# Re-homing the staging buffers of the one-hot tables, with three whole-table lookups instead of four and earlier index prefetch

A Trainium2 kernel in raw Bass, reviewed for correctness before it was run.

## The reference

~~~python
import numpy as np
import jax
import jax.numpy as jnp
def _softmax(x, axis=-1):
    return jax.nn.softmax(x, axis=axis)
def _gelu(x):
    return jax.nn.gelu(x, approximate=True)
def _silu(x):
    return jax.nn.silu(x)
def _sigmoid(x):
    return jax.nn.sigmoid(x)
def _layernorm(x, axis=-1, eps=1e-05):
    m = jnp.mean(x, axis=axis, keepdims=True)
    v = jnp.var(x, axis=axis, keepdims=True)
    return (x - m) / jnp.sqrt(v + eps)
def _scatter_add(tgt, idx, src, axis=0):
    return tgt.at[idx].add(src)
def _segment_sum(src, seg, n):
    return jax.ops.segment_sum(src, seg, n)
kernel_name = 'mk_dlrm_tower_d1_rec_r8_31a26a'
def setup_inputs(seed: int=0):
    np.random.seed(seed)
    _w = jnp.asarray
    def _rec_inputs():
        import jax
        import jax.numpy as jnp
        _tk = jax.random.key(seed)
        ids = jnp.stack([jax.random.randint(jax.random.fold_in(_tk, 200 + f), (2048,), 0, v, jnp.int32) for f, v in enumerate([12500, 12500, 1000, 1250, 12500, 12500, 1000, 1000, 1250, 12500, 1000, 125000, 12500, 12500, 1250, 12500, 1000, 12500, 1250, 1000, 1000, 1000, 1000, 1000, 1000, 1000])], axis=1)
        tbl_0 = 0.05 * jax.random.normal(jax.random.fold_in(_tk, 500 + 0), (12500, 128), jnp.float32)
        tbl_1 = 0.05 * jax.random.normal(jax.random.fold_in(_tk, 500 + 1), (12500, 128), jnp.float32)
        tbl_2 = 0.05 * jax.random.normal(jax.random.fold_in(_tk, 500 + 2), (1000, 128), jnp.float32)
        tbl_3 = 0.05 * jax.random.normal(jax.random.fold_in(_tk, 500 + 3), (1250, 128), jnp.float32)
        tbl_4 = 0.05 * jax.random.normal(jax.random.fold_in(_tk, 500 + 4), (12500, 128), jnp.float32)
        tbl_5 = 0.05 * jax.random.normal(jax.random.fold_in(_tk, 500 + 5), (12500, 128), jnp.float32)
        tbl_6 = 0.05 * jax.random.normal(jax.random.fold_in(_tk, 500 + 6), (1000, 128), jnp.float32)
        tbl_7 = 0.05 * jax.random.normal(jax.random.fold_in(_tk, 500 + 7), (1000, 128), jnp.float32)
        tbl_8 = 0.05 * jax.random.normal(jax.random.fold_in(_tk, 500 + 8), (1250, 128), jnp.float32)
        tbl_9 = 0.05 * jax.random.normal(jax.random.fold_in(_tk, 500 + 9), (12500, 128), jnp.float32)
        tbl_10 = 0.05 * jax.random.normal(jax.random.fold_in(_tk, 500 + 10), (1000, 128), jnp.float32)
        tbl_11 = 0.05 * jax.random.normal(jax.random.fold_in(_tk, 500 + 11), (125000, 128), jnp.float32)
        tbl_12 = 0.05 * jax.random.normal(jax.random.fold_in(_tk, 500 + 12), (12500, 128), jnp.float32)
        tbl_13 = 0.05 * jax.random.normal(jax.random.fold_in(_tk, 500 + 13), (12500, 128), jnp.float32)
        tbl_14 = 0.05 * jax.random.normal(jax.random.fold_in(_tk, 500 + 14), (1250, 128), jnp.float32)
        tbl_15 = 0.05 * jax.random.normal(jax.random.fold_in(_tk, 500 + 15), (12500, 128), jnp.float32)
        tbl_16 = 0.05 * jax.random.normal(jax.random.fold_in(_tk, 500 + 16), (1000, 128), jnp.float32)
        tbl_17 = 0.05 * jax.random.normal(jax.random.fold_in(_tk, 500 + 17), (12500, 128), jnp.float32)
        tbl_18 = 0.05 * jax.random.normal(jax.random.fold_in(_tk, 500 + 18), (1250, 128), jnp.float32)
        tbl_19 = 0.05 * jax.random.normal(jax.random.fold_in(_tk, 500 + 19), (1000, 128), jnp.float32)
        tbl_20 = 0.05 * jax.random.normal(jax.random.fold_in(_tk, 500 + 20), (1000, 128), jnp.float32)
        tbl_21 = 0.05 * jax.random.normal(jax.random.fold_in(_tk, 500 + 21), (1000, 128), jnp.float32)
        tbl_22 = 0.05 * jax.random.normal(jax.random.fold_in(_tk, 500 + 22), (1000, 128), jnp.float32)
        tbl_23 = 0.05 * jax.random.normal(jax.random.fold_in(_tk, 500 + 23), (1000, 128), jnp.float32)
        tbl_24 = 0.05 * jax.random.normal(jax.random.fold_in(_tk, 500 + 24), (1000, 128), jnp.float32)
        tbl_25 = 0.05 * jax.random.normal(jax.random.fold_in(_tk, 500 + 25), (1000, 128), jnp.float32)
        _rk = jax.random.fold_in(_tk, 7)
        r_dense = -0.000520686 + 1.00062 * jax.random.normal(jax.random.fold_in(_rk, 101), (2048, 128), jnp.float32)
        W_top1 = 0.0456912 * jax.random.normal(jax.random.fold_in(_tk, 801), (479, 512), jnp.float32)
        W_top2 = 0.0441942 * jax.random.normal(jax.random.fold_in(_tk, 802), (512, 256), jnp.float32)
        W_top3 = 0.0625 * jax.random.normal(jax.random.fold_in(_tk, 803), (256, 1), jnp.float32)
        b_top1 = jnp.zeros((512,), jnp.float32)
        b_top2 = jnp.zeros((256,), jnp.float32)
        return (r_dense, ids, tbl_0, tbl_1, tbl_2, tbl_3, tbl_4, tbl_5, tbl_6, tbl_7, tbl_8, tbl_9, tbl_10, tbl_11, tbl_12, tbl_13, tbl_14, tbl_15, tbl_16, tbl_17, tbl_18, tbl_19, tbl_20, tbl_21, tbl_22, tbl_23, tbl_24, tbl_25, W_top1, b_top1, W_top2, b_top2, W_top3)
    r_dense, ids, tbl_0, tbl_1, tbl_2, tbl_3, tbl_4, tbl_5, tbl_6, tbl_7, tbl_8, tbl_9, tbl_10, tbl_11, tbl_12, tbl_13, tbl_14, tbl_15, tbl_16, tbl_17, tbl_18, tbl_19, tbl_20, tbl_21, tbl_22, tbl_23, tbl_24, tbl_25, W_top1, b_top1, W_top2, b_top2, W_top3 = _rec_inputs()
    def _L0_rec_setup():
        import jax, jax.numpy as jnp
        import numpy as np
        B, NUM_EMBS, D = (2048, 26, 128)
        key = jax.random.key(seed)
        k1, k2 = jax.random.split(key)
        dense = jax.random.normal(k1, (B, D), dtype=jnp.float32)
        embs = jax.random.normal(k2, (B, NUM_EMBS, D), dtype=jnp.float32)
        return {'dense': dense, 'embs': embs}
    _L0_rec_all = _L0_rec_setup()
    _L0_rec_in = {k: v for k, v in _L0_rec_all.items() if k in ()}
    del _L0_rec_all
    return {'r_dense': r_dense, 'ids': ids, 'tbl_0': tbl_0, 'tbl_1': tbl_1, 'tbl_2': tbl_2, 'tbl_3': tbl_3, 'tbl_4': tbl_4, 'tbl_5': tbl_5, 'tbl_6': tbl_6, 'tbl_7': tbl_7, 'tbl_8': tbl_8, 'tbl_9': tbl_9, 'tbl_10': tbl_10, 'tbl_11': tbl_11, 'tbl_12': tbl_12, 'tbl_13': tbl_13, 'tbl_14': tbl_14, 'tbl_15': tbl_15, 'tbl_16': tbl_16, 'tbl_17': tbl_17, 'tbl_18': tbl_18, 'tbl_19': tbl_19, 'tbl_20': tbl_20, 'tbl_21': tbl_21, 'tbl_22': tbl_22, 'tbl_23': tbl_23, 'tbl_24': tbl_24, 'tbl_25': tbl_25, 'W_top1': W_top1, 'b_top1': b_top1, 'W_top2': W_top2, 'b_top2': b_top2, 'W_top3': W_top3}
def reference(r_dense, ids, tbl_0, tbl_1, tbl_2, tbl_3, tbl_4, tbl_5, tbl_6, tbl_7, tbl_8, tbl_9, tbl_10, tbl_11, tbl_12, tbl_13, tbl_14, tbl_15, tbl_16, tbl_17, tbl_18, tbl_19, tbl_20, tbl_21, tbl_22, tbl_23, tbl_24, tbl_25, W_top1, b_top1, W_top2, b_top2, W_top3):
    import jax
    import jax.numpy as jnp
    def _L0_rec_ref(dense, embs):
        import jax, jax.numpy as jnp
        import numpy as np
        B, NUM_EMBS, D = (2048, 26, 128)
        T = jnp.concatenate([dense[:, None, :], embs], axis=1)
        N = T.shape[1]
        Z = jnp.einsum('bnd,bmd->bnm', T, T)
        iu0, iu1 = jnp.triu_indices(N, k=1)
        return Z[:, iu0, iu1]
    e = jnp.stack([tbl_0[ids[:, 0]], tbl_1[ids[:, 1]], tbl_2[ids[:, 2]], tbl_3[ids[:, 3]], tbl_4[ids[:, 4]], tbl_5[ids[:, 5]], tbl_6[ids[:, 6]], tbl_7[ids[:, 7]], tbl_8[ids[:, 8]], tbl_9[ids[:, 9]], tbl_10[ids[:, 10]], tbl_11[ids[:, 11]], tbl_12[ids[:, 12]], tbl_13[ids[:, 13]], tbl_14[ids[:, 14]], tbl_15[ids[:, 15]], tbl_16[ids[:, 16]], tbl_17[ids[:, 17]], tbl_18[ids[:, 18]], tbl_19[ids[:, 19]], tbl_20[ids[:, 20]], tbl_21[ids[:, 21]], tbl_22[ids[:, 22]], tbl_23[ids[:, 23]], tbl_24[ids[:, 24]], tbl_25[ids[:, 25]]], axis=1)
    z = _L0_rec_ref(r_dense, e)
    z = z.reshape(z.shape[0], -1)
    h = jnp.concatenate([z, r_dense], axis=1)
    h = jnp.maximum(h @ W_top1 + b_top1, 0.0)
    h = jnp.maximum(h @ W_top2 + b_top2, 0.0)
    y = h @ W_top3
    return y
_drawn_inputs = setup_inputs
def setup_inputs(seed=0):
    import zlib
    import numpy as np
    out = dict(_drawn_inputs(seed))
    spreads = {'b_top1': (0.0, 0.1), 'b_top2': (0.0, 0.1)}
    factors = {}
    for name, (base, spread) in spreads.items():
        noise = np.random.default_rng([zlib.crc32(name.encode()), seed]).standard_normal(out[name].shape)
        drawn = base * np.exp(spread * noise) if base else spread * noise
        out[name] = jnp.asarray(drawn.astype(out[name].dtype))
    for name, factor in factors.items():
        out[name] = (out[name] * factor).astype(out[name].dtype)
    return out
~~~

## The kernel before

This version deadlocked:

~~~text
DeadlockException: Deadlock detected!
simulate(): machine quiescent with 6 timeline(s) still parked — deadlock:
  core 0 I-125: parked on SemWait { wait: SyncWait { sync_type: semaphore, id: 151, ant_name: Some("lo_ready"), wait_mode: sem_ge_imm, wait_value: Some(8), wait_reg: None }, receive_overhead_ns: 0 }
  core 0 I-1348: parked on SemWait { wait: SyncWait { sync_type: semaphore, id: 155, ant_name: Some("look_free"), wait_mode: sem_ge_imm, wait_value: Some(18), wait_reg: None }, receive_overhead_ns: 7 }
  core 0 I-1351: parked on DeviceAcquire { device: Engine { engine: DVE, component: WAIT_STAGE }, role: OTHER, parts: DeviceParts { mask: 65535, mode: 0 } }
  core 0 I-2240: parked on SemWait { wait: SyncWait { sync_type: semaphore, id: 115, ant_name: Some("ids_near_landed0"), wait_mode: sem_ge_imm, wait_value: Some(16), wait_reg: None }, receive_overhead_ns: 4 }
  core 0 I-3038: parked on SemWait { wait: SyncWait { sync_type: semaphore, id: 155, ant_name: Some("look_free"), wait_mode: sem_ge_imm, wait_value: Some(15), wait_reg: None }, receive_overhead_ns: 12 }
  core 0 I-501: parked on SemWait { wait: SyncWait { sync_type: semaphore, id: 154, ant_name: Some("turned"), wait_mode: sem_ge_imm, wait_value: Some(11), wait_reg: None }, receive_overhead_ns: 8 }
  Core 0: ACT waits for SP, SP waits for DVE, DVE waits for ACT.
[cut]
~~~

Parts that the change does not touch are left out, as marked.

~~~python
from contextlib import ExitStack
import concourse.bass as bass
from concourse import mybir
F32 = mybir.dt.float32
F32R = mybir.dt.float32r
F16 = mybir.dt.float16
I32 = mybir.dt.int32
U32 = mybir.dt.uint32
ALU = mybir.AluOpType
ACT = mybir.ActivationFunctionType
P = 128
ONEHOT = 10
RING = 4
MAX_ROUND = 4
LOW_BITS = 12
BLOCKS = 4
def plan(table_rows):
    nt = len(table_rows)
    least = min(table_rows)
    small = [f for f in range(nt) if table_rows[f] == least]
    first = ONEHOT - 7
    onehot = sorted(small[-7:] + small[:first])
    runs = []
    for n in range(nt + 1):
        if n - 1 in onehot:
            continue
        if runs and runs[-1][-1] == n - 1 and len(runs[-1]) < MAX_ROUND:
            runs[-1].append(n)
        else:
            runs.append([n])
    return onehot, runs[1:] + runs[:1]
def pair_weight_pieces(nv, half, per_chunk):
    def triu(n, m):
        return n * nv - n * (n + 1) // 2 + m - n - 1
    pieces = []
    for m in range(nv - 1):
        pieces.append((triu(m, m + 1), min(half, nv - 1 - m), m // per_chunk, m % per_chunk * half, 1))
    for n in range(half):
        pieces.append((triu(n, nv - half + n), 1, (nv - 1) // per_chunk, (nv - 1) % per_chunk * half + n, 1))
        m = nv - half + n
        while m < nv - 1:
            cnt = min(nv - 1 - m, per_chunk - m % per_chunk)
            pieces.append((triu(n, m + 1), cnt, m // per_chunk, m % per_chunk * half + n + nv - m - 1, half - 1))
            m += cnt
    return pieces
def dlrm_tower(nc, r_dense, ids, tables, W1, b1, W2, b2, W3, out):
    B, NT = ids.shape
    D = r_dense.shape[1]
    F1, F2 = W1.shape[1], W2.shape[1]
    NV = NT + 1
    HALF = (NV - 1) // 2
    PAIRS = NV * HALF
    TILES = B // P
    UNITS = TILES // 2
    END = UNITS - 1
    Q = 2 * P
    NJ, NI = 4, P // 4
    PER = NI // BLOCKS
    F1C, F2C = F1 // P, F2 // P
    PC = -(-PAIRS // P)
    MC = NV // PC
    KP = MC * HALF
    K = ONEHOT
    LOOKS_FIRST = ((1, 0), (3, 2), (5, 4), (7, 6), (8,), (9,))
    LOOKS = ((0, 2), (4, 6), (8, 9), (1, 3), (5,), (7,))
    WHOLE = (1, 3, 5, 7)
    IDS_PLACE = 7
    onehot, rounds = plan([t.shape[0] for t in tables])
    NR = len(rounds)
    flat = [n for r in rounds for n in r]
    place = {n: i for i, n in enumerate(flat)}
    dense_round = [r for r in range(NR) if 0 in rounds[r]][0]
    V = tables[onehot[0]].shape[0]
    CH = 8
    VP = V // CH
    VP16 = VP // 16 * 16
    assert VP * CH == V and VP <= P and V <= 2048 and D == P and F1C == 4 and F2C == 2 and K % 2 == 0
    assert NV % 2 == 1 and MC * PC == NV and KP <= P and 2 * PER * NV <= 512 and dense_round == NR - 1
    w1_pieces = pair_weight_pieces(NV, HALF, MC)
    STORED = 16 * NJ
    SHUFFLED = 16 * (PC + 1)
    WEIGHTS = 16 * (len(w1_pieces) + 5)
    dots = nc.dram_tensor("dots", (2, NV, NV, Q), F32, kind="Internal").ap()
    dots_last = nc.dram_tensor("dots_last", (2, NV, NV, P), F32, kind="Internal").ap()
    ids_rows = nc.dram_tensor("ids_rows", (UNITS, K, Q), F16, kind="Internal").ap()
    with ExitStack() as ctx:
        def sb(name, shape, dt):
            return ctx.enter_context(nc.sbuf_tensor(name, shape, dt))
        def psum(name, shape, dt):
            return ctx.enter_context(nc.psum_tensor(name, shape, dt))
        def sem(name):
            return ctx.enter_context(nc.semaphore(name))
        T = sb("T", [P, 3, P, NV], F32)
        tab_hi = sb("tab_hi", [P, K, CH, D], F32R)
        tab_lo = sb("tab_lo", [P, K, CH, D], F32R)
        hot = sb("hot", [P, 2, CH, Q], F32R)
        rows = sb("rows", [P, 2, len(flat), D], F32)
        gram = sb("gram", [P, 2, NV, Q // NJ], F32)
        pairs = sb("pairs", [P, 2, PC, Q], F32)
        dense = sb("dense", [P, 2, Q], F32)
        w1 = sb("w1", [P, PC + 1, F1], F32)
        w2 = sb("w2", [P, F1C, F2], F32)
        w3 = sb("w3", [P, F2C], F32)
        bias1 = sb("bias1", [P, F1C], F32)
        bias2 = sb("bias2", [P, F2C], F32)
        h1 = sb("h1", [P, F1C, Q], F32)
        h2 = sb("h2", [P, F2C, 2, P], F32)
        y = sb("y", [P, TILES], F32)
        ids_all = sb("ids_all", [P, TILES, NT], I32)
        ids_first = sb("ids_first", [P, NT], I32)
        ids_near = sb("ids_near", [P, 2, K, Q], F16)
        ident = sb("ident", [P, P], F32)
        minus_row = sb("minus_row", [P, 1], F32)
        spare = T[:, 2].rearrange("p q n -> p (q n)")
        ids_hot = spare[:, 2 * CH * D:2 * CH * D + K * (TILES - 1) + P]
        ident_half = spare[0:K, 5 * CH * D // 2:5 * CH * D // 2 + P * K // 2].bitcast(F16).rearrange("p (k o) -> p k o", k=K)
        ids_t = rows[:, 1, IDS_PLACE:].rearrange("p n d -> p (n d)").bitcast(F16)[0:K, 0:B]
        def table_at(region, first):
            return region[:, first:first + CH * D].rearrange("p (c d) -> p c d", c=CH)
        gram_flat = gram[:].rearrange("p s n q -> p (s n q)")
        raw_slots = [table_at(spare, 0), table_at(spare, CH * D), table_at(gram_flat, 2 * CH * D)]
        whole_raw = [table_at(pairs[:].rearrange("p a c q -> p (a c q)"), 0), table_at(w1[:].rearrange("p c f -> p (c f)"), 0),
                     table_at(w2[:].rearrange("p c f -> p (c f)"), 0), table_at(h1[:].rearrange("p f q -> p (f q)"), 0)]
        in_turn = [k for k in range(K) if k not in WHOLE]
        raw = [whole_raw[WHOLE.index(k)] if k in WHOLE else raw_slots[in_turn.index(k) % 3] for k in range(K)]
        top = [table_at(gram_flat, 0), table_at(gram_flat, CH * D),
               table_at(ids_near[:, 0].rearrange("p k q -> p (k q)").bitcast(F32), 0)]
        look_ps = psum("look_ps", [P, RING, 512], F32)
        gram_ps = psum("gram_ps", [P, 2, 512], F32)
        mlp_ps = psum("mlp_ps", [P, 2, 2, Q], F32)
        ids_first_landed = sem("ids_first_landed")
        ids_landed = sem("ids_landed")
        dense_landed = [sem(f"dense_landed{l}") for l in range(2)]
        rows_landed = [[sem(f"rows_landed{l}_{r}") for r in range(NR)] for l in range(2)]
        ids_rows_stored = sem("ids_rows_stored")
        ids_near_landed = [sem(f"ids_near_landed{i}") for i in range(2)]
        raw_landed = [sem(f"raw_landed{k}") for k in range(K)]
        weights_landed = sem("weights_landed")
        dots_stored = sem("dots_stored")
        shuffled = [sem(f"shuffled{i}") for i in range(2)]
        dots_last_stored = [sem(f"dots_last_stored{l}") for l in range(2)]
        shuffled_last = [[sem(f"shuffled_last{l}_{c}") for c in range(PC)] for l in range(2)]
        stored = sem("stored")
        ident_zero = sem("ident_zero")
        ident_ready = sem("ident_ready")
        ident_half_ready = sem("ident_half_ready")
        minus_row_ready = sem("minus_row_ready")
        ids_hot_ready = sem("ids_hot_ready")
        ids_turned = sem("ids_turned")
        ids_t_ready = sem("ids_t_ready")
        ids_spread = sem("ids_spread")
        ids_relative = sem("ids_relative")
        top_ready = sem("top_ready")
        hi_ready = sem("hi_ready")
        lo_ready = sem("lo_ready")
        hot_ready = sem("hot_ready")
        hot_looked = sem("hot_looked")
        turned = sem("turned")
        look_free = sem("look_free")
        dense_ready = sem("dense_ready")
        gram_done = sem("gram_done")
        gram_free = sem("gram_free")
        l1_done = sem("l1_done")
        h1_ready = sem("h1_ready")
        l2_done = sem("l2_done")
        h2_ready = sem("h2_ready")
        l3_done = sem("l3_done")
        y_ready = sem("y_ready")
        ids_v = ids.rearrange("(p t) f -> p t f", p=P)
        dense_v = r_dense.rearrange("(p t) d -> p t d", p=P)
        def second(u):
# ... lines 172 to 176 left out
        def looks(u):
            return LOOKS if u else LOOKS_FIRST
        looked_first = [k for g in LOOKS_FIRST for k in g]
        looked = [k for g in LOOKS for k in g]
        def look_count(u, k):
            return K * u + (looked if u else looked_first).index(k) + 1
        def split_count(k):
            return looked.index(k) + 1
        def first_half(u):
# ... lines 186 to 190 left out
        START = [("look", 0, 0), ("look", 0, 1), ("turn", 0, 0, 0), ("look", 0, 2), ("turn", 0, 0, 1),
# ... lines 192 to 197 left out
        use_of = {key: i for i, key in enumerate(order)}
        assert NR == 5 and K == 10 and len(use_of) == len(order) == UNITS * (len(LOOKS) + 2 * NR)
        def bank_of(key):
            return use_of[key] % RING
# ... lines 202 to 232 left out
        def last_pairs(l, c):
            return pairs[0:KP, END % 2, c, l * P:(l + 1) * P]
        block = ctx.enter_context(nc.Block())
        @block.sync
        def _(sp):
            def load_raw(k):
                if k not in WHOLE and in_turn.index(k) >= 3:
                    sp.wait_ge(lo_ready, in_turn.index(k) - 2)
                src = tables[onehot[k]].rearrange("(p c) d -> p c d", c=CH)
                sp.dma_start(raw[k][0:VP16], src[0:VP16]).then_inc(raw_landed[k], 16)
                sp.dma_start(raw[k][VP16:VP], src[VP16:VP]).then_inc(raw_landed[k], 16)
            def load_dense(u, l):
                t = 2 * u + l
                if u > 0:
                    sp.wait_ge(turned, NR * (t - 1))
                sp.dma_start(rows[:, l, place[0], :], dense_v[:, t, :]).then_inc(dense_landed[l], 16)
            def load_ids_near(u):
                if u >= 2:
                    sp.wait_ge(hot_ready, K * (u - 1))
                sp.dma_start(ids_near[:, u % 2], ids_rows[u:u + 1].rearrange("u k q -> u (k q)")
                             .to_broadcast([P, K * Q])).then_inc(ids_near_landed[u % 2], 16)
            def load_pair_weights(c):
                for w_row, cnt, chunk, r, step in w1_pieces:
                    if chunk == c:
                        sp.dma_start(w1[r:r + step * (cnt - 1) + 1:step, c, :], W1[w_row:w_row + cnt, :]
                                     ).then_inc(weights_landed, 16)
            def load_small_weights():
                sp.dma_start(w1[:, PC, :], W1[PAIRS:PAIRS + D, :]).then_inc(weights_landed, 16)
                with nc.allow_non_contiguous_dma(reason="a few hundred words"):
                    sp.dma_start(w3[:], W3.rearrange("(c p) o -> p (c o)", p=P)).then_inc(weights_landed, 16)
                    sp.dma_start(bias1[:], b1.rearrange("(c p) -> p c", p=P)).then_inc(weights_landed, 16)
                    sp.dma_start(bias2[:], b2.rearrange("(c p) -> p c", p=P)).then_inc(weights_landed, 16)
            def shuffle(u):
                if u >= 2:
                    sp.wait_ge(shuffled[u % 2], SHUFFLED * (u // 2))
                sp.wait_ge(gram_free, 2 * BLOCKS * (u + 1))
                for j in range(NJ):
                    sp.dma_start(*dots_store(dots[u % 2], j, 0, 2 * NI)).then_inc(dots_stored, 16)
                if u >= 2:
                    sp.wait_ge(l1_done, 2 * (u - 1))
                sp.wait_ge(dots_stored, STORED * (u + 1))
                for c in range(PC):
                    sp.dma_start(*pairs_load(dots[u % 2], c, pairs[0:KP, u % 2, c])).then_inc(shuffled[u % 2], 16)
                sp.dma_start(*far_load(dots[u % 2], pairs[0:KP, u % 2, PC - 1])).then_inc(shuffled[u % 2], 16)
            def shuffle_last(l, groups, chunks):
                sp.wait_ge(gram_free, BLOCKS * (2 * END + l + 1))
                for j in groups:
                    sp.dma_start(*dots_store(dots_last[l], j, l * NI, (l + 1) * NI)).then_inc(dots_last_stored[l], 16)
                if l == 0:
                    sp.wait_ge(l1_done, 2 * (END - 1))
                sp.wait_ge(dots_last_stored[l], STORED)
                for c in chunks:
                    sp.dma_start(*pairs_load(dots_last[l], c, last_pairs(l, c))).then_inc(shuffled_last[l][c], 16)
                if l == 0:
                    sp.dma_start(*far_load(dots_last[l], last_pairs(l, PC - 1))).then_inc(shuffled_last[l][PC - 1], 16)
            sp.dma_start(ids_first[:], ids_v[:, 0, :]).then_inc(ids_first_landed, 16)
            sp.dma_start(ids_all[:], ids_v).then_inc(ids_landed, 16)
            for k in range(7):
                load_raw(k)
            load_dense(0, 0)
            load_raw(7)
            load_raw(8)
            load_small_weights()
            sp.wait_ge(ids_t_ready, UNITS)
            sp.dma_start(ids_rows.rearrange("u k q -> k u q"), ids_t.rearrange("k (u q) -> k u q", u=UNITS)
                         ).then_inc(ids_rows_stored, 16)
            load_raw(9)
            sp.wait_ge(ids_rows_stored, 16)
            load_ids_near(1)
            load_dense(0, 1)
            load_pair_weights(2)
            for u in range(END):
                load_dense(u + 1, 0)
                if u > 0 and u + 2 < UNITS:
                    load_ids_near(u + 2)
                load_dense(u + 1, 1)
                if u == 0:
                    sp.wait_ge(lo_ready, split_count(WHOLE[1]))
                    load_pair_weights(0)
                shuffle(u)
                if u == 0:
                    load_pair_weights(1)
                    sp.wait_ge(lo_ready, split_count(WHOLE[2]))
                    sp.dma_start(w2[:], W2.rearrange("(c p) f -> p c f", p=P)).then_inc(weights_landed, 16)
                    sp.wait_ge(hi_ready, K)
                    load_ids_near(2)
            shuffle_last(0, range(NJ), range(PC))
            shuffle_last(1, range(NJ // 2), range(0, PC, 2))
            sp.wait_ge(y_ready, UNITS + 1)
            sp.dma_start(out.rearrange("(p t) o -> p (t o)", p=P), y[:]).then_inc(stored, 16)
            sp.wait_ge(stored, 16)
        @block.gpsimd
        def _(pool):
            nc.gpsimd.memset(ident[:], 0.0).then_inc(ident_zero, 1)
            pool.wait_ge(ident_zero, 1)
            nc.gpsimd.affine_select(out=ident[:], in_=ident[:], compare_op=ALU.not_equal, fill=1.0, base=0,
                                    pattern=[[-1, P]], channel_multiplier=1).then_inc(ident_ready, 1)
            nc.gpsimd.iota(minus_row[:], pattern=[[0, 1]], base=0, channel_multiplier=-CH,
                           allow_small_or_imprecise_dtypes=True).then_inc(minus_row_ready, 1)
            def gather(t):
                if t == 0:
                    pool.wait_ge(ids_first_landed, 16)
                if t == 1:
                    pool.wait_ge(ids_landed, 16)
                index = ids_first if t == 0 else ids_all[:, t]
                for r in range(NR):
                    if t >= 2:
                        pool.wait_ge(turned, NR * (t - 2) + r + 1)
                    if t == 1 and r == 2:
                        pool.wait_ge(ids_rows_stored, 16)
                    for n in rounds[r]:
                        if n == 0:
                            continue
                        pool.indirect_dma_start(
                            rows[:, t % 2, place[n], :], None, tables[n - 1],
                            bass.IndirectOffsetOnAxis(ap=index[:, n - 1:n].bitcast(U32), axis=0),
                        ).then_inc(rows_landed[t % 2][r], 16)
            for t in range(TILES):
                gather(t)
        @block.vector
        def _(dve):
            def split(k):
                i = split_count(k) - 1
                lead = top[2 if k in WHOLE else i % 2]
                dve.wait_ge(raw_landed[k], 32)
                if k in WHOLE:
                    dve.wait_ge(hot_looked, look_count(0, k))
                    dve.wait_ge(hi_ready, i)
                elif i >= 2:
                    dve.wait_ge(hi_ready, i - 1)
                nc.vector.tensor_scalar(lead[:VP].bitcast(I32), raw[k][:VP].bitcast(I32), -(1 << LOW_BITS),
                                        None, ALU.bitwise_and).then_inc(top_ready, 1)
                dve.wait_ge(top_ready, i + 1)
                nc.vector.tensor_tensor(tab_lo[:VP, k], raw[k][:VP], lead[:VP], ALU.subtract).then_inc(lo_ready, 1)
            def compare(u, at):
                k = (looked if u else looked_first)[at]
                if u == 0:
# ... lines 370 to 374 left out
                for c in range(CH):
                    eq = nc.vector.tensor_scalar(hot[:VP, at % 2, c], ids_near[:VP, u % 2, k], float(c), None,
                                                 ALU.is_equal)
                eq.then_inc(hot_ready, 1)
# ... lines 379 to 382 left out
                if u == END:
                    dst = dense[:, u % 2, l * P:(l + 1) * P].rearrange("p (g s i) -> p g s i", g=2, s=2)
                else:
                    dst = dense[:, u % 2].rearrange("p (g s l i) -> p l g s i", g=2, s=2, l=2)[:, l]
                nc.vector.tensor_copy(dst, T_tile(u, l)[:, :, 0].rearrange("p (g i s) -> p g s i", g=2, s=2)
                                      ).then_inc(dense_ready, 1)
            def gram_out(u, l):
                if u == 0 and l == 0:
                    dve.wait_ge(hi_ready, len(in_turn))
                if u > 0 and l == 0:
                    dve.wait_ge(dots_stored, STORED * u)
                for b in range(BLOCKS):
                    dve.wait_ge(gram_done, BLOCKS * (2 * u + l) + b + 1)
                    first = l * NI + b * PER
                    nc.vector.tensor_copy(gram[:, :, :, first:first + PER],
                                          gram_ps[:, b % 2, 0:2 * PER * NV].rearrange("p (i s n) -> p s n i", s=2, n=NV)
                                          ).then_inc(gram_free, 1)
            nc.vector.memset(ids_hot[:, K * TILES:], 0.0).then_inc(ids_hot_ready, 1)
            dve.wait_ge(ident_ready, 1)
            nc.vector.tensor_copy(ident_half, ident[0:K, 0:K].rearrange("p (k o) -> p k o", o=1).to_broadcast([K, K, P])
                                  ).then_inc(ident_half_ready, 1)
            dve.wait_ge(ids_landed, 16)
            ids_hot_v = ids_hot[:, 0:K * TILES].rearrange("p (t k) -> p t k", k=K)
            nc.vector.tensor_copy(ids_hot_v[:, :, 0:1], ids_all[:, :, onehot[0]:onehot[0] + 1]).then_inc(ids_hot_ready, 1)
            nc.vector.tensor_copy(ids_hot_v[:, :, 1:3], ids_all[:, :, onehot[1]:onehot[2] + 1]).then_inc(ids_hot_ready, 1)
            nc.vector.tensor_copy(ids_hot_v[:, :, 3:], ids_all[:, :, onehot[3]:onehot[-1] + 1]).then_inc(ids_hot_ready, 1)
            for at in range(K):
                if looked_first[at] not in WHOLE:
                    split(looked_first[at])
                compare(0, at)
            compare(1, 0)
            dense_out(0, 0)
            for u in range(END):
                gram_out(u, 0)
                for at in range(1, 5):
                    compare(u + 1, at)
                if u == 0:
                    split(WHOLE[0])
                compare(u + 1, 5)
                dense_out(u, 1)
                if u == 0:
                    split(WHOLE[1])
                compare(u + 1, 6)
                gram_out(u, 1)
                if u == 0:
                    split(WHOLE[2])
                compare(u + 1, 7)
                if u == 0:
                    split(WHOLE[3])
                compare(u + 1, 8)
                compare(u + 1, 9)
                if u + 2 < UNITS:
                    compare(u + 2, 0)
                dense_out(u + 1, 0)
            gram_out(END, 0)
            dense_out(END, 1)
            gram_out(END, 1)
        @block.scalar
        def _(act):
            def hi_out(k):
                i = split_count(k) - 1
                act.wait_ge(top_ready, i + 1)
                nc.scalar.copy(tab_hi[:VP, k], top[2 if k in WHOLE else i % 2][:VP]).then_inc(hi_ready, 1)
            def spread_out(j):
                act.wait_ge(ids_spread, j + 1)
                nc.scalar.activation(ids_near[:VP, 0, 2 * j:2 * j + 2], spread_bank(j)[:VP].rearrange(
                    "p (k q) -> p k q", k=2), ACT.Identity, bias=minus_row[:VP]).then_inc(ids_relative, 2)
            def make_relative(u):
                act.wait_ge(ids_near_landed[u % 2], 16 * ((u + 1) // 2))
                nc.scalar.activation(ids_near[:VP, u % 2], ids_near[:VP, u % 2], ACT.Identity,
                                     bias=minus_row[:VP]).then_inc(ids_relative, K)
            def look_out(u, g):
                if g == 0 and u > 0:
                    act.wait_ge(gram_done, BLOCKS * (2 * u - 1))
                ks = sorted(looks(u)[g])
                act.wait_ge(hot_looked, max(look_count(u, k) for k in ks))
                n0 = onehot[ks[0]] + 1
                src = look_ps[:, bank_of(("look", u, g))]
                if len(ks) == 1:
                    nc.scalar.copy(T_unit(u)[:, :, :, n0], src[:, 0:Q].rearrange("p (l q) -> p l q", l=2)
                                   ).then_inc(look_free, 1)
                else:
                    n1 = onehot[ks[1]] + 1
                    nc.scalar.copy(T_unit(u)[:, :, :, n0:n1 + 1:n1 - n0].rearrange("p l q n -> p n l q"),
                                   src.rearrange("p (n l q) -> p n l q", n=2, l=2)).then_inc(look_free, 1)
            def turn_out(u, l, r):
                n, cnt = rounds[r][0], len(rounds[r])
                act.wait_ge(turned, NR * (2 * u + l) + r + 1)
                if r == dense_round and u > 0:
                    act.wait_ge(dense_ready, 2 * u - 1 + l)
                nc.scalar.copy(T_tile(u, l)[:, :, n:n + cnt].rearrange("p q n -> p n q"),
                               look_ps[:, bank_of(("turn", u, l, r)), 0:cnt * P].rearrange("p (n q) -> p n q", n=cnt)
                               ).then_inc(look_free, 1)
            def h1_out(u, half):
                if u == 0 and half == 0:
                    act.wait_ge(weights_landed, WEIGHTS)
                act.wait_ge(l1_done, 2 * u + half + 1)
                if u > 0 and half == 0:
                    act.wait_ge(l2_done, u)
                for f in l1_order(u)[half * F1C // 2:(half + 1) * F1C // 2]:
                    nc.scalar.activation(h1[:, f], mlp_ps[:, f // 2, f % 2], ACT.Relu, bias=bias1[:, f:f + 1]
                                         ).then_inc(h1_ready, 1)
            def h2_out(u):
# ... lines 486 to 494 left out
                    relu.then_inc(h2_ready, 1)
            def y_out(u):
                act.wait_ge(l3_done, u + 1)
                nc.scalar.copy(y[:, 2 * u:2 * u + 2], mlp_ps[:, 1, 0, 0:2]).then_inc(y_ready, 1)
            def last_h1_out(l):
                for step in range(F1C if l else F1C // 2):
                    act.wait_ge(l1_done, 2 * END + 2 * l + step + 1)
                    for f in ([step] if l else [2 * step, 2 * step + 1]):
                        nc.scalar.activation(h1[:, f, l * P:(l + 1) * P], last_l1(l, f), ACT.Relu,
                                             bias=bias1[:, f:f + 1]).then_inc(h1_ready, 1)
            def last_h2_out(l):
                for f in range(F2C):
                    act.wait_ge(l2_done, UNITS + (f + 1 if l else 0))
                    nc.scalar.activation(h2[:, f, l].rearrange("p (g i s) -> p g s i", g=2, s=2),
                                         last_l2(l, f).rearrange("p (g s i) -> p g s i", g=2, s=2),
                                         ACT.Relu, bias=bias2[:, f:f + 1]).then_inc(h2_ready, 1)
            def last_y_out(l):
                act.wait_ge(l3_done, UNITS + l)
                nc.scalar.copy(y[:, TILES - 2 + l:TILES - 1 + l], last_l3(l)).then_inc(y_ready, 1)
            def last_store(groups):
                act.wait_ge(gram_free, BLOCKS * TILES)
                for j in groups:
                    act.dma_start(*dots_store(dots_last[1], j, NI, 2 * NI)).then_inc(dots_last_stored[1], 16)
            def last_load(chunks):
                act.wait_ge(dots_last_stored[1], STORED)
                for c in chunks:
                    act.dma_start(*pairs_load(dots_last[1], c, last_pairs(1, c))).then_inc(shuffled_last[1][c], 16)
                act.dma_start(*far_load(dots_last[1], last_pairs(1, PC - 1))).then_inc(shuffled_last[1][PC - 1], 16)
            act.wait_ge(ids_turned, 1)
            nc.scalar.copy(ids_t[:, 0:Q], mlp_ps[0:K, 0, 0]).then_inc(ids_t_ready, 1)
            act.wait_ge(minus_row_ready, 1)
            for j in range(K // 2):
                spread_out(j)
            hi_out(0)
            look_out(0, 0)
            hi_out(2)
            for g in range(4):
                cnt = min(2, UNITS - 1 - 2 * g)
                act.wait_ge(ids_turned, g + 2)
                nc.scalar.copy(ids_t[:, (2 * g + 1) * Q:(2 * g + 1 + cnt) * Q], ids_bank(g)[0:K, 0:cnt * Q]
                               ).then_inc(ids_t_ready, cnt)
            look_out(0, 1)
            turn_out(0, 0, 0)
            hi_out(4)
            look_out(0, 2)
            turn_out(0, 0, 1)
            hi_out(6)
            look_out(0, 3)
            turn_out(0, 0, 2)
            hi_out(8)
            make_relative(1)
            hi_out(9)
            look_out(0, 4)
            turn_out(0, 0, 3)
            turn_out(0, 0, 4)
            look_out(0, 5)
            for u in range(END):
                turn_out(u, 1, 0)
                turn_out(u, 1, 1)
                if u > 1:
                    h2_out(u - 2)
                look_out(u + 1, 0)
                if u + 2 < UNITS:
                    make_relative(u + 2)
                turn_out(u, 1, 2)
                look_out(u + 1, 1)
                if u == 0:
                    hi_out(WHOLE[0])
                turn_out(u, 1, 3)
                turn_out(u, 1, 4)
                if u > 1:
                    y_out(u - 2)
                look_out(u + 1, 2)
                if u == 0:
                    hi_out(WHOLE[1])
                turn_out(u + 1, 0, 0)
                if u > 0:
                    h1_out(u - 1, 0)
                turn_out(u + 1, 0, 1)
                if u > 0:
                    h1_out(u - 1, 1)
                if u == 0:
                    hi_out(WHOLE[2])
                look_out(u + 1, 3)
                if u == 0:
                    hi_out(WHOLE[3])
                turn_out(u + 1, 0, 2)
                turn_out(u + 1, 0, 3)
                look_out(u + 1, 4)
                turn_out(u + 1, 0, 4)
                look_out(u + 1, 5)
            turn_out(END, 1, 0)
            turn_out(END, 1, 1)
            h2_out(END - 2)
            h1_out(END - 1, 0)
            turn_out(END, 1, 2)
            turn_out(END, 1, 3)
            h1_out(END - 1, 1)
            turn_out(END, 1, 4)
            y_out(END - 2)
            h2_out(END - 1)
            last_store(range(NJ // 2, NJ))
            last_h1_out(0)
            y_out(END - 1)
            last_load(range(1, PC, 2))
            last_h2_out(0)
            last_y_out(0)
            last_h1_out(1)
            last_h2_out(1)
            last_y_out(1)
        @block.tensor
        def _(pe):
            def take_bank(key):
                if use_of[key] >= RING:
                    pe.wait_ge(look_free, use_of[key] - RING + 1)
                return bank_of(key)
            def look(u, g):
                bank = take_bank(("look", u, g))
                for k in looks(u)[g]:
                    at, slot = sorted(looks(u)[g]).index(k), (look_count(u, k) - 1) % 2
                    dst = look_ps[:, bank, at * Q:(at + 1) * Q]
                    pe.wait_ge(hot_ready, look_count(u, k))
                    if u == 0 and k in WHOLE:
                        pe.wait_ge(raw_landed[k], 32)
                        for c in range(CH):
                            mm = pe.matmul(dst, raw[k][:VP, c], hot[:VP, slot, c].bitcast(F32),
                                           start=(c == 0), stop=(c == CH - 1))
                        mm.then_inc(hot_looked, 1)
                        continue
                    if u <= 1:
                        pe.wait_ge(hi_ready, split_count(k))
                        pe.wait_ge(lo_ready, split_count(k))
                    for c in range(CH):
                        for half, w in enumerate((tab_hi, tab_lo)):
                            mm = pe.matmul(dst, w[:VP, k, c], hot[:VP, slot, c],
                                           start=(c == 0 and half == 0), stop=(c == CH - 1 and half == 1))
                    mm.then_inc(hot_looked, 1)
            def turn(u, l, r):
# ... lines 633 to 654 left out
            def layer1(u, first, end):
                for i in range(first, end):
                    f, c = l1_order(u)[i // (PC + 1)], i % (PC + 1)
                    if i == 0:
# ... lines 659 to 661 left out
                        pe.wait_ge(dense_ready, 2 * u + 2)
                    if u > 0 and c == 0 and f == 0:
                        pe.wait_ge(h2_ready, F2C * u)
                    if u > 0 and c == 0 and f == 2:
                        pe.wait_ge(y_ready, u if u < END - 1 else u - 1)
                    kk = P if c == PC else KP
                    rhs = dense[:, u % 2] if c == PC else pairs[:kk, u % 2, c]
                    mm = pe.matmul(mlp_ps[:, f * 2 // F1C, f % 2], w1[:kk, c, f * P:(f + 1) * P], rhs,
                                   start=(c == 0), stop=(c == PC))
                    if c == PC and f % 2 == 1:
                        mm.then_inc(l1_done, 1)
            def layer2(u, first, end):
                for i in range(first, end):
                    f, c = i // F1C, i % F1C
                    if i == 0:
                        pe.wait_ge(h1_ready, F1C * (u + 1))
                    mm = pe.matmul(mlp_ps[:, 0, f], w2[:, c, f * P:(f + 1) * P], h1[:, c],
                                   start=(c == 0), stop=(c == F1C - 1))
                    if i == F2C * F1C - 1:
# ... lines 681 to 690 left out
            def last_layer1(l):
                def product(f, c, first):
                    if c == PC:
                        rhs, kk = dense[:, END % 2, l * P:(l + 1) * P], P
                    else:
                        pe.wait_ge(shuffled_last[l][c], 32 if c == PC - 1 else 16)
                        rhs, kk = pairs[:KP, END % 2, c, l * P:(l + 1) * P], KP
                    return pe.matmul(last_l1(l, f), w1[:kk, c, f * P:(f + 1) * P], rhs,
                                     start=(c == first), stop=(c == PC - 1))
                pe.wait_ge(dense_ready, 2 * END + l + 1)
# ... lines 701 to 714 left out
            def last_layer2(l):
                for f in range(F2C):
                    for c in range(F1C):
                        if f == 0:
                            pe.wait_ge(h1_ready, F1C * (END + l) + c + 1)
                        mm = pe.matmul(last_l2(l, f), w2[:, c, f * P:(f + 1) * P], h1[:, c, l * P:(l + 1) * P],
                                       start=(c == 0), stop=(c == F1C - 1))
                    if l == 1 or f == F2C - 1:
# ... lines 723 to 758 left out
            look(0, 5)
            pe.wait_ge(ids_t_ready, UNITS)
            for u in range(END):
                if u > 1:
# ... lines 763 to 830 left out
            last_layer3(0)
            pe.wait_ge(y_ready, UNITS)
            pe.wait_ge(gram_free, BLOCKS * TILES)
            last_layer1(1)
            last_layer2(1)
            last_layer3(1)
_INS = ['r_dense', 'ids'] + [f'tbl_{i}' for i in range(26)] + ['W_top1', 'b_top1', 'W_top2', 'b_top2', 'W_top3']
def kernel(**inputs):
# ... lines 839 to 844 left out
    for name in _INS:
        a = _np.ascontiguousarray(inputs[name])
        arrays[f"in_{name}_dram"] = a
        args.append(nc.dram_tensor(f"in_{name}_dram", a.shape, _mybir.dt.from_np(a.dtype), kind="ExternalInput").ap())
    out = nc.dram_tensor("out_0_dram", (inputs['r_dense'].shape[0], 1), _mybir.dt.float32, kind="ExternalOutput").ap()
# ... lines 850 to 853 left out
~~~

## The change

The kernel looks up ten small tables by one-hot matmuls, splitting each table into a high and a low float32r part, while the first unit reads some tables whole in fp32. The change cuts the whole-read tables from four to three and stages them in `w1`, `pairs` and `h1`. `w2` becomes the scratch for the high part of the late splits, so `ids_near[:, 0]` is free once unit 0's compares are done. The index rows of unit 2 can then be loaded at the top of the first trip, which removes the cycle between SP, ACT and DVE.

~~~diff
--- before.py
+++ after.py
@@ -60,11 +60,11 @@
     PC = -(-PAIRS // P)
     MC = NV // PC
     KP = MC * HALF
     K = ONEHOT
-    LOOKS_FIRST = ((1, 0), (3, 2), (5, 4), (7, 6), (8,), (9,))
-    LOOKS = ((0, 2), (4, 6), (8, 9), (1, 3), (5,), (7,))
-    WHOLE = (1, 3, 5, 7)
+    LOOKS_FIRST = ((1, 0), (3, 2), (5, 4), (6, 7), (8,), (9,))
+    LOOKS = ((0, 2), (4, 6), (7, 8), (9, 1), (3,), (5,))
+    WHOLE = (1, 3, 5)
     IDS_PLACE = 7
     onehot, rounds = plan([t.shape[0] for t in tables])
     NR = len(rounds)
     flat = [n for r in rounds for n in r]
@@ -118,14 +118,14 @@
         def table_at(region, first):
             return region[:, first:first + CH * D].rearrange("p (c d) -> p c d", c=CH)
         gram_flat = gram[:].rearrange("p s n q -> p (s n q)")
         raw_slots = [table_at(spare, 0), table_at(spare, CH * D), table_at(gram_flat, 2 * CH * D)]
-        whole_raw = [table_at(pairs[:].rearrange("p a c q -> p (a c q)"), 0), table_at(w1[:].rearrange("p c f -> p (c f)"), 0),
-                     table_at(w2[:].rearrange("p c f -> p (c f)"), 0), table_at(h1[:].rearrange("p f q -> p (f q)"), 0)]
+        whole_raw = [table_at(w1[:].rearrange("p c f -> p (c f)"), 0), table_at(pairs[:].rearrange("p a c q -> p (a c q)"), 0),
+                     table_at(h1[:].rearrange("p f q -> p (f q)"), 0)]
         in_turn = [k for k in range(K) if k not in WHOLE]
         raw = [whole_raw[WHOLE.index(k)] if k in WHOLE else raw_slots[in_turn.index(k) % 3] for k in range(K)]
         top = [table_at(gram_flat, 0), table_at(gram_flat, CH * D),
-               table_at(ids_near[:, 0].rearrange("p k q -> p (k q)").bitcast(F32), 0)]
+               table_at(w2[:].rearrange("p c f -> p (c f)"), 0)]
         look_ps = psum("look_ps", [P, RING, 512], F32)
         gram_ps = psum("gram_ps", [P, 2, 512], F32)
         mlp_ps = psum("mlp_ps", [P, 2, 2, Q], F32)
         ids_first_landed = sem("ids_first_landed")
@@ -286,37 +286,37 @@
                 if l == 0:
                     sp.dma_start(*far_load(dots_last[l], last_pairs(l, PC - 1))).then_inc(shuffled_last[l][PC - 1], 16)
             sp.dma_start(ids_first[:], ids_v[:, 0, :]).then_inc(ids_first_landed, 16)
             sp.dma_start(ids_all[:], ids_v).then_inc(ids_landed, 16)
-            for k in range(7):
+            for k in range(6):
                 load_raw(k)
             load_dense(0, 0)
+            load_raw(6)
+            load_small_weights()
             load_raw(7)
-            load_raw(8)
-            load_small_weights()
             sp.wait_ge(ids_t_ready, UNITS)
             sp.dma_start(ids_rows.rearrange("u k q -> k u q"), ids_t.rearrange("k (u q) -> k u q", u=UNITS)
                          ).then_inc(ids_rows_stored, 16)
+            load_raw(8)
             load_raw(9)
             sp.wait_ge(ids_rows_stored, 16)
             load_ids_near(1)
             load_dense(0, 1)
             load_pair_weights(2)
             for u in range(END):
                 load_dense(u + 1, 0)
-                if u > 0 and u + 2 < UNITS:
+                if u + 2 < UNITS:
                     load_ids_near(u + 2)
                 load_dense(u + 1, 1)
                 if u == 0:
+                    sp.wait_ge(lo_ready, split_count(WHOLE[0]))
+                    load_pair_weights(0)
                     sp.wait_ge(lo_ready, split_count(WHOLE[1]))
-                    load_pair_weights(0)
                 shuffle(u)
                 if u == 0:
                     load_pair_weights(1)
-                    sp.wait_ge(lo_ready, split_count(WHOLE[2]))
+                    sp.wait_ge(hi_ready, K)
                     sp.dma_start(w2[:], W2.rearrange("(c p) f -> p c f", p=P)).then_inc(weights_landed, 16)
-                    sp.wait_ge(hi_ready, K)
-                    load_ids_near(2)
             shuffle_last(0, range(NJ), range(PC))
             shuffle_last(1, range(NJ // 2), range(0, PC, 2))
             sp.wait_ge(y_ready, UNITS + 1)
             sp.dma_start(out.rearrange("(p t) o -> p (t o)", p=P), y[:]).then_inc(stored, 16)
@@ -423,13 +423,11 @@
                 if u == 0:
                     split(WHOLE[1])
                 compare(u + 1, 6)
                 gram_out(u, 1)
+                compare(u + 1, 7)
                 if u == 0:
                     split(WHOLE[2])
-                compare(u + 1, 7)
-                if u == 0:
-                    split(WHOLE[3])
                 compare(u + 1, 8)
                 compare(u + 1, 9)
                 if u + 2 < UNITS:
                     compare(u + 2, 0)
@@ -535,16 +533,17 @@
                                ).then_inc(ids_t_ready, cnt)
             look_out(0, 1)
             turn_out(0, 0, 0)
             hi_out(4)
+            hi_out(6)
             look_out(0, 2)
             turn_out(0, 0, 1)
-            hi_out(6)
+            hi_out(7)
+            hi_out(8)
             look_out(0, 3)
             turn_out(0, 0, 2)
-            hi_out(8)
+            hi_out(9)
             make_relative(1)
-            hi_out(9)
             look_out(0, 4)
             turn_out(0, 0, 3)
             turn_out(0, 0, 4)
             look_out(0, 5)
@@ -572,13 +571,11 @@
                     h1_out(u - 1, 0)
                 turn_out(u + 1, 0, 1)
                 if u > 0:
                     h1_out(u - 1, 1)
+                look_out(u + 1, 3)
                 if u == 0:
                     hi_out(WHOLE[2])
-                look_out(u + 1, 3)
-                if u == 0:
-                    hi_out(WHOLE[3])
                 turn_out(u + 1, 0, 2)
                 turn_out(u + 1, 0, 3)
                 look_out(u + 1, 4)
                 turn_out(u + 1, 0, 4)
~~~

## The check

The check is the build for the chip, then a run in the instruction-level simulator with its race detector on. The run must end, and the outputs must be finite and agree with the reference within bounds. The ways it can end:

A. it passes
B. a data race: two accesses to the same memory (SBUF, PSUM or DRAM) that nothing orders, a PSUM bank conflict among them
C. a semaphore race: a wait that different increments can meet, or an increment or clear that is not ordered with a wait and can change what the wait sees
D. deadlock or hang: instructions wait on each other for ever, whether the build finds the cycle, the simulator stops, or the run times out
E. NaN or inf turns up in an output or on the way
F. wrong values: finite, but they differ from the reference by more than the check allows
G. a read of memory that was never written or still holds another tile's data, or an access out of bounds
H. the build refuses the kernel: no space, an operand or instruction that the hardware rules do not allow, or a check of the builder such as low-precision accumulation
I. the chip stops the program with an error

## The review, before the run

**Numbering.** `looked` is now 0,2,4,6,7,8,9,1,3,5. `split_count` gives 1 to 7 for the tables in turn and 8, 9, 10 for tables 1, 3, 5. DVE splits and ACT `hi_out` calls both follow that order, so `top_ready`, `hi_ready` and `lo_ready` keep their meaning.

**Old cycle.** ACT's `make_relative(2)` needs `load_ids_near(2)`. SP now issues that load before any `lo_ready` wait of the loop, behind only `hot_ready >= 10` and `turned >= 5`. The cycle is gone.

**Start phase, deadlock.**
- `hi_out(6)` needs split 6, which needs `lo_ready >= 1` for its load, `hi_ready >= 2` and `hot_looked >= 4`. All come earlier.
- `hi_out(8)` needs `hi_ready >= 4`, `hot_looked >= 6` and a load behind `ids_t_ready` and `lo_ready >= 3`. None of these waits on a later ACT step.
- `hi_out(9)` needs `hi_ready >= 5` and `hot_looked >= 7`. Safe.

**First trip, deadlock.**
- Split 1 waits `hi_ready >= 7`; split 3 waits 8, after `look_out(1, 1)`; split 5 waits 9, after `look_out(1, 2)`.
- `look(1, 3)` needs hi 8, `look(1, 4)` needs 9 and `look(1, 5)` needs 10, each behind an earlier ACT step.

**Raw slots.** Loads 6, 7, 8, 9 wait `lo_ready` 1, 2, 3, 4, freeing the slots of tables 0, 2, 4, 6. Correct. The `spare` slots are done before `look_out(1, 0)`, since PE waits `lo_ready` 7 in `look(0, 5)`.

**Whole tables.**
- Table 1 covers chunks 0 and 1 of `w1`. Chunks 2 and 3 load early and are disjoint. `load_pair_weights(0)` waits `lo_ready` 8. Safe.
- Table 3 covers `pairs[:, 0]` and `pairs[:, 1, 0]`. `shuffle(0)` follows `lo_ready` 9. Safe.
- Table 5 is in `h1`. The first `h1_out` follows PE work behind `look(1, 5)`, which waits `lo_ready` 10. Safe.

**`gram`.** `gram_out(0, 0)` waits `hi_ready >= len(in_turn)` = 7. The late splits do not use `gram`, and the low-part reads are on DVE itself. Safe.

**`ids_near[:, 0]`.** It is no longer scratch. `hot_ready >= 10` covers every unit-0 compare. Landed counts are 16, 32 and 48 as expected.

**`w2`, the least trusted place.** `top[2]` is now all 1024 words of `w2`. A split has two readers of `lead`:
- ACT's `hi_out`, which waits `top_ready` and increments `hi_ready`;
- DVE's `tensor_tensor(tab_lo[:VP, k], raw[k][:VP], lead[:VP], ALU.subtract)`, which increments `lo_ready`.

Both start from the same `top_ready`, so neither implies the other. Before the weight DMA into `w2`, SP has only `sp.wait_ge(hi_ready, K)`.

For table 5, `hi_ready` = 10 says that ACT's copy ended. ACT knows of DVE only up to the tenth `top_ready`, from the `tensor_scalar`. The subtract comes after that and signals `lo_ready` = 10, which SP never awaits.

SP's other waits on the way are `lo_ready` 9, `gram_free` 8 and `dots_stored`, all before split 5 in DVE's order. PE does wait `lo_ready` 10 in `look(1, 5)`, but nothing passes that to SP before the DMA.

So the DMA write of `w2` and the DVE read of `w2` are unordered. The subtract takes about 1.2 µs and ACT's copy about 1.0 µs. DMA latency probably hides the overlap, so values would likely be right. An ordering-based race detector should still report it. A wait on `lo_ready >= K` beside the `hi_ready` wait would close it.

**Numerics and semaphores.** Table 7 moves to the same hi/lo path as its neighbours. Each changed compute semaphore has one producing engine. `WEIGHTS` still counts five extra DMAs. Shapes fit exactly.

Chances: A 0.16, B 0.71, C 0.02, D 0.06, E 0.01, F 0.02, G 0.01, H 0.01, I 0.00.

Forecast: B

## The result

The version failed with a data race.

~~~text
RaceCondition: Single-core race (core 0)
WRITE(w2) without proper synchronization with prior op READ(w2) which is DVE instruction #146, but this WRITE is only synchronized with DVE instructions through #145.
Prior Instruction I-1342 : DVE TensorTensor wait:S[top_ready]>=8 out=[dt.float32r@tab_lo_set+1024:[[10240, 125], [1, 1024]]] in=[dt.float32@w1_set:[[2048, 125], [1, 1024]], dt.float32@w2_set:[[1024, 125], [1, 1024]]] op=AluOpType.subtract  update:S[lo_ready]++1
Current Instruction I-1358 : DVE TensorScalarPtr wait:S[hi_ready]>=8 out=[dt.int32@w2_set:[[1024, 125], [1, 1024]]] in=[dt.int32@pairs_set:[[1536, 125], [1, 1024]], -4096] op0=AluOpType.bitwise_and reverse0=False op1=AluOpType.bypass reverse1=False apply_transpose=False is_tensor_scalar_addr=False is_scalar_tensor_tensor=False is_tensor_tensor_scan=False negate_second_output=False  update:S[top_ready]++1
~~~

## The repair

A later version passed the same check. Against the failing version:

~~~diff
--- before.py
+++ after.py
@@ -309,18 +309,19 @@
                 load_dense(u + 1, 1)
                 if u == 0:
                     sp.wait_ge(lo_ready, split_count(WHOLE[0]))
                     load_pair_weights(0)
                     sp.wait_ge(lo_ready, split_count(WHOLE[1]))
                 shuffle(u)
                 if u == 0:
                     load_pair_weights(1)
                     sp.wait_ge(hi_ready, K)
+                    sp.wait_ge(lo_ready, K)
                     sp.dma_start(w2[:], W2.rearrange("(c p) f -> p c f", p=P)).then_inc(weights_landed, 16)
             shuffle_last(0, range(NJ), range(PC))
             shuffle_last(1, range(NJ // 2), range(0, PC, 2))
             sp.wait_ge(y_ready, UNITS + 1)
             sp.dma_start(out.rearrange("(p t) o -> p (t o)", p=P), y[:]).then_inc(stored, 16)
             sp.wait_ge(stored, 16)
         @block.gpsimd
         def _(pool):
             nc.gpsimd.memset(ident[:], 0.0).then_inc(ident_zero, 1)
@@ -352,18 +353,19 @@
         @block.vector
         def _(dve):
             def split(k):
                 i = split_count(k) - 1
                 lead = top[2 if k in WHOLE else i % 2]
                 dve.wait_ge(raw_landed[k], 32)
                 if k in WHOLE:
                     dve.wait_ge(hot_looked, look_count(0, k))
                     dve.wait_ge(hi_ready, i)
+                    dve.wait_ge(lo_ready, i)
                 elif i >= 2:
                     dve.wait_ge(hi_ready, i - 1)
                 nc.vector.tensor_scalar(lead[:VP].bitcast(I32), raw[k][:VP].bitcast(I32), -(1 << LOW_BITS),
                                         None, ALU.bitwise_and).then_inc(top_ready, 1)
                 dve.wait_ge(top_ready, i + 1)
                 nc.vector.tensor_tensor(tab_lo[:VP, k], raw[k][:VP], lead[:VP], ALU.subtract).then_inc(lo_ready, 1)
             def compare(u, at):
                 k = (looked if u else looked_first)[at]
                 if u == 0:
~~~

## Which parts matter

Each of these was run through the same check:

- only the part of the repair at lines 318 to 318 (from `sp.dma_start(w2[:], W2.rearrange("(c p) f -> p c f", p=P)).then_inc(we`) of the failing version: failed with a data race, as before
- only the part of the repair at lines 361 to 361 (from `elif i >= 2:`) of the failing version: failed with a data race, as before

## Why

The fault is in the scratch `top[2]`, which the change places on `w2`. All three whole-table splits use that one buffer, and at least two later writers of it do not wait for the last reader.

Each split does two things with `lead`. A `tensor_scalar` masks the raw table into it and increments `top_ready`. Then two readers start from that increment. One is ACT's `hi_out`, which increments `hi_ready`. The other is DVE's own `tensor_tensor(tab_lo[:VP, k], raw[k][:VP], lead[:VP], ALU.subtract)`, which increments `lo_ready`. So `hi_ready` proves that the mask and ACT's copy are finished. It proves nothing about the subtract.

**The reported race.** I-1342 writes `tab_lo_set+1024`, which is table 1 (1 × 1024 words), reads `w1_set` and `w2_set`, and waits `top_ready` >= 8. It is the subtract of `split(1)`, where i = 7. I-1358 reads `pairs_set`, writes `w2_set` and waits `hi_ready` >= 8. It is the mask of `split(3)`, where i = 8.

Between them the printed code has `compare(1, 5)` and `dense_out(0, 1)`. Before its mask, `split(3)` waits for `raw_landed`, `hot_looked` and `hi_ready` 8. The `hi_ready` 8 of table 1 leads back only to `top_ready` 8, the mask just before the subtract. That fits the tool's count: synchronised through #145, while the reader is #146. The checker does not take queue order on DVE here as proof that the earlier instruction has finished.

The tables in turn do not have this gap. They alternate between two buffers. Split i follows split i-1's wait on `top_ready` i, a DVE increment that comes after the subtract of split i-2.

**The second race.** Before the weight DMA into `w2`, SP waits `hi_ready` 10, which does not cover the subtract of `split(5)`, the tenth `lo_ready`. SP has awaited `lo_ready` only up to 9.

**The repair.** `dve.wait_ge(lo_ready, i)` makes each whole split wait until all i earlier subtracts have completed. That removes the reported race, and it covers `split(5)` after `split(3)` too. `sp.wait_ge(lo_ready, K)` makes the DMA wait for the tenth subtract. `hi_ready` K stays necessary for ACT's reads.

Each line was run alone and each run still failed with a data race, so both are needed. Both add real ordering on the reader's own completion, so they cure the fault. No line of the repair is unrelated to it.

The messages of the two partial runs are not printed. That the run with only the DVE line failed on the weight DMA follows from the code and from the SP line being all that was missing.

The earlier version had the same two gaps, with `ids_near[:, 0]` as scratch and `load_ids_near(2)` as the DMA. Its run stopped in a deadlock, and no run shows whether it would have raced.

## On a chip

The reported DVE pair would probably do no harm: the PSUM page of the Trainium skill calls the VectorE queue strict FIFO, the vector engine page has a DRAIN after each op, and other DVE work lies between the two; the stale results measured there are reads after writes, not this write after a read. The DMA pair is a real hazard with little margin: by the timing formulas on the skill pages the subtract takes about 1.2 µs against about 1.0 µs for ACT's copy, and the first byte of a hardware-generated DMA comes about 0.6 µs after issue, so the overlap would probably be hidden, but a delayed subtract would put weight values into `tab_lo` of table 5. No chip run is shown.

## The review in hindsight

The forecast B was right, and the deciding step was sound: the two readers of `lead` start from the same `top_ready`, "so neither implies the other". Its race, the weight DMA against the subtract of table 5, is borne out by the run with only the DVE line, which still raced.

It is not the race the tool reported first. The review listed the split waits, "split 3 waits 8", only to look for a deadlock, and never asked whether `hi_ready` 8 also covers the subtract of `split(1)` before the next mask overwrites `w2`. Its own finding answers that with no, because `top[2 if k in WHOLE else i % 2]` gives every whole split the same buffer.

The paragraph on `gram` shows the assumption behind the miss: "the low-part reads are on DVE itself. Safe." Order on one engine was taken as completion. The stronger ground for `gram` is that PE waits `lo_ready` 7 in `look(0, 5)`.

The proposed fix, a `lo_ready` wait on SP, was therefore half of the repair. Alone it still failed.

## What to carry to other kernels

When a scratch buffer has two readers on different engines, every later writer must be ordered after both completions, directly or through a chain of waits; one reader's semaphore need not cover the other. This holds when the later writer is on the same engine as a reader: the race detector here wants a wait or an explicit drain, not queue order. When a pair of alternating buffers becomes a single one, look again at which wait used to cover the older reader. After finding one such writer, list all the others: here each of the two waits alone still left a data race.
